# A change to a kernel

A Trainium2 kernel in raw Bass. Each change is traced through the code before it is run; then its result is given, and at the end why.

## The inputs

From the reference program:

~~~python
kernel_name = 'mk_gnn_preln_d2_gnn_r64_7be0e9'
~~~

The reference program's inputs, by name, type and shape:

~~~text
x: float32 [100000, 64]
src: int32 [50000]
dst: int32 [50000]
edge_attr_16: float32 [50000, 16]
L0_gnn_W_l: float32 [64, 384]
L0_gnn_W_r: float32 [64, 384]
L0_gnn_att: float32 [6, 64]
L0_gnn_bias: float32 [64]
L1_gnn_W: float32 [80, 64]
L1_gnn_b: float32 [64]
~~~

## The kernel

This version passes the check below. Parts that the changes do not touch are left out, as marked.

~~~python
import math
from contextlib import ExitStack
import concourse.bass as bass
from concourse import mybir
F32 = mybir.dt.float32
BF16 = mybir.dt.bfloat16
I32 = mybir.dt.int32
U32 = mybir.dt.uint32
ALU = mybir.AluOpType
ACT = mybir.ActivationFunctionType
AX = mybir.AxisListType
P = 128
EPS = 1e-5
BIG = 1e30
SELU_L = 1.0507009873554805
SELU_A = 1.6732632423543772
SELU_LA = SELU_L * SELU_A
LN_EXP_SET = 6
class Chain:
    def __init__(self, eng, sem):
        self.eng, self.sem, self.start, self.n = eng, sem, 0, 0
    def turn(self, i, per_loop):
        self.start, self.n, self.per_loop = self.base + i * per_loop, 0, per_loop
    def enter(self):
        self.base = self.start + self.n
    def leave(self, turns):
        assert self.n == self.per_loop, (self.n, self.per_loop)
        self.start, self.n = self.base + turns * self.per_loop, 0
    def mark(self, ins):
        ins.then_inc(self.sem, 1)
        self.n += 1
        return self.n
    def wait(self, n):
        self.eng.wait_ge(self.sem, self.start + n)
    def step(self, ins):
        self.wait(self.mark(ins))
def gnn_program(nc, x, src, dst, edge_attr, w_l, w_r, att, bias0, w1, bias1, out):
    N, D = x.shape
    E = src.shape[0]
    H = att.shape[0]
    EW = edge_attr.shape[1]
    KW = D + EW
    CT = 4
    PER = 2 * CT
    TURNS = -(-E // (P * PER))
    T = TURNS * PER
    FULL = E // T
    REST = E - FULL * T
    HD = H * D
    NZ = HD // P
    ROWS = 8
    BLOCK = 2 * ROWS * P
    LAST = N - BLOCK
    assert (TURNS - 1) * BLOCK < N <= TURNS * BLOCK and NZ == 3 and FULL == P - 1
    h1_table = nc.dram_tensor("h1_table", (N, D), F32).ap()
    stash = nc.dram_tensor("stash", (P, T, 3 * D), F32).ap()
    x1_edges = nc.dram_tensor("x1_edges", (P, T, D), F32).ap()
    h1_edges = nc.dram_tensor("h1_edges", (P, T, D), F32).ap()
    keep = ExitStack()
    last_row = [N - 1]
    def sb(name, shape, dt=F32, ctx=keep):
        return ctx.enter_context(nc.sbuf_tensor(name, shape, dt))
    def sem(name):
        return keep.enter_context(nc.semaphore(name))
    def exists(i, c):
        return not isinstance(i, int) or 0 <= 2 * i + c < 2 * TURNS
    def ago(i, c, k):
        return i + (c - k) // 2, (c - k) % 2
    def wait_from(eng, semaphore, value):
        if not isinstance(value, int) or value > 0:
            eng.wait_ge(semaphore, value)
    def r3(ap, f):
        return ap.rearrange("p (r f) -> p r f", f=f)
    with keep:
# ... lines 75 to 112 left out
        with ExitStack() as own:
            def tmp(name, shape, dt=F32):
                return sb(name, shape, dt, own)
# ... lines 116 to 122 left out
            bidf = tmp("bidf", [P, 2])
            before = tmp("before", [P, P])
            dg = tmp("dg", [P, 2, P])
            eq = tmp("eq", [P, P])
# ... lines 127 to 132 left out
            rows_ps = own.enter_context(nc.psum_tensor("rows_ps", [P, 2, P], F32))
# ... lines 134 to 139 left out
            def _(pool):
                nc.gpsimd.memset(src_i[:, :], 0).then_inc(zeroed, 1)
                nc.gpsimd.memset(dst_i[:, :], N).then_inc(zeroed, 1)
                for t in (att_blk[:, :, :], base_w[:, :], w1_blk[:, :]):
                    nc.gpsimd.memset(t, 0.0).then_inc(zeroed, 1)
                nc.gpsimd.memset(ident[:, :], 0.0).then_inc(pooled, 1)
                nc.gpsimd.memset(before[:, :], 1.0).then_inc(pooled, 1)
                pool.wait_ge(pooled, 2)
                nc.gpsimd.affine_select(out=ident[:, :], in_=ident[:, :], compare_op=ALU.not_equal, fill=1.0,
                                        base=0, pattern=[[-1, P]], channel_multiplier=1).then_inc(pooled, 1)
                nc.gpsimd.affine_select(out=before[:, :], in_=before[:, :], compare_op=ALU.is_gt, fill=0.0,
                                        base=0, pattern=[[-1, P]], channel_multiplier=1).then_inc(pooled, 1)
            @block.sync
# ... lines 153 to 158 left out
                def load(to, what):
                    sp.dma_start(to, what).then_inc(loaded_w, 16)
                    n_w[0] += 16
# ... lines 162 to 176 left out
            def _(pe):
                pe.wait_ge(diag, 1)
                nc.tensor.matmul(rows_ps[:, :, :], ones[:, :], dg[:, :, :], start=True, stop=True).then_inc(rowed, 1)
            @block.vector
            def _(dve):
# ... lines 182 to 216 left out
                for pen, k, row, own_node in ((pen_a, 0, row_a, a), (pen_a, 1, row_b, a),
# ... lines 218 to 220 left out
                    if pen is pen_a and k == 0:
                        do.step(v.tensor_tensor(same_aa[:, :], eq[:, :], ident[:, :], ALU.subtract))
                        do.step(v.tensor_tensor(eq[:, :], eq[:, :], before[:, :], ALU.mult))
                        do.step(v.tensor_reduce(cnt[:, 0:1], eq[:, :], AX.X, ALU.add))
                    if pen is pen_b and k == 0:
# ... lines 226 to 263 left out
        with ExitStack() as own:
            def tmp(name, shape, dt=F32):
                return sb(name, shape, dt, own)
            def pair(name, shape, dt=F32):
                return [tmp(f"{name}{c}", shape, dt) for c in range(2)]
            R2 = 2 * ROWS
            idx_c = pair("idx_c", [P, CT, 2], U32)
            xe = pair("xe", [P, CT, 2, D])
            xd = pair("xd", [P, ROWS, D])
            he = pair("he", [P, CT * 2 * D])
            hd = pair("hd", [P, ROWS * D])
            h1 = pair("h1", [P, ROWS * D])
            stats = pair("stats", [P, R2, 6])
            sumq = pair("sumq", [P, R2, 2])
            diff = pair("diff", [P, R2])
            var = pair("var", [P, R2])
            lnv = pair("lnv", [P, R2])
            rstd = pair("rstd", [P, R2])
            stats1 = pair("stats1", [P, ROWS, 6])
            sumq1 = pair("sumq1", [P, ROWS, 2])
            diff1 = pair("diff1", [P, ROWS])
            var1 = pair("var1", [P, ROWS])
            lnv1 = pair("lnv1", [P, ROWS])
            rstd1 = pair("rstd1", [P, ROWS])
            xc = [tmp(f"xc{k}", [P, ROWS, D]) for k in range(4)]
            heT = pair("heT", [P, CT * P])
            hdT = pair("hdT", [P, ROWS * D])
            relu_z = pair("relu_z", [P, 2 * NZ, CT * P])
            scoreT = pair("scoreT", [P, CT * P])
            gexp = pair("gexp", [P, ROWS * D])
            grelu = pair("grelu", [P, ROWS * D])
            x1 = pair("x1", [P, ROWS, D])
            res = pair("res", [P, ROWS * D])
            def ps(name, shape):
                return own.enter_context(nc.psum_tensor(name, shape, F32))
            tr_e = ps("tr_e", [P, CT * P])
            tr_d = ps("tr_d", [P, CT * P])
            z_ps = [ps(f"z_ps{k}", [P, CT * P]) for k in range(3)]
            sc_ps = ps("sc_ps", [P, CT * P])
            sel_ps = ps("sel_ps", [P, CT, 2 * H])
            mm_d = ps("mm_d", [P, ROWS * D])
            idx_ready, gathered, x_ready, x_stashed, h_stashed, h1_stored, out_stored = (
                [sem(f"{n}{c}") for c in range(2)] for n in
                ("idx_ready", "gathered", "x_ready", "x_stashed", "h_stashed", "h1_stored", "out_stored"))
            hd_tr, hd_T, mm_ready = (
                [sem(f"{n}{layer}") for layer in range(2)] for n in ("hd_transposed", "hdT_ready", "mm_ready"))
            (mm_read, var_ready, rstd_ready, h_ready, he_tr, he_T, z_ready, relu_ready, round_ready, scoreT_ready,
             sel_ready, scores_done, gat_act, x1_ready, var1_ready,
             rstd1_ready, h1_ready, res_ready, dve_step, act_step) = (sem(n) for n in (
                 "mm_read", "var_ready", "rstd_ready", "h_ready", "he_transposed", "heT_ready", "z_ready", "relu_ready",
                 "round_ready", "scoreT_ready", "sel_ready", "scores_done",
                 "gat_act", "x1_ready", "var1_ready", "rstd1_ready", "h1_ready",
                 "res_ready", "dve_step", "act_step"))
            block = own.enter_context(nc.Block())
            LASTI = TURNS - 1
            def kth(i, c):
                return 2 * i + (c + 1)
            def nodes(i):
                return LAST if isinstance(i, int) and i == LASTI else i * BLOCK
            def dense_rows(dram, i, c):
                return dram[bass.ds(nodes(i), BLOCK), :].rearrange("(p u) f -> p u f", u=2 * ROWS)[:, c * ROWS:(c + 1) * ROWS, :]
            @block.gpsimd
            def _(pool):
                last_row[0] = pool.to_reg(N - 1)
                def gathers(i, c):
                    pool.wait_ge(idx_ready[c], 16 * (i + 1))
                    pool.sem_inc(admitted, 1)
                    for j in range(CT):
                        for s in range(2):
                            nc.gpsimd.indirect_dma_start(
                                xe[c][:, j, s, :], None, x,
                                bass.IndirectOffsetOnAxis(ap=idx_c[c][:, j, s:s + 1], axis=0),
                                bounds_check=last_row[0], oob_is_err=False).then_inc(gathered[c], 16)
                for c in range(2):
                    gathers(0, c)
                with pool.Fori(1, TURNS) as i:
                    for c in range(2):
                        pool.wait_ge(h_ready, 2 * i + (c - 1))
                        pool.wait_ge(x_stashed[c], 16 * i)
                        gathers(i, c)
            @block.sync
            def _(sp):
                def load_idx(i, c):
                    sp.dma_start(idx_c[c][:, :, :], gather_idx[:, bass.ds(i * PER + CT * c, CT), :]).then_inc(idx_ready[c], 16)
                def load_x(i, c):
                    sp.dma_start(xd[c][:, :, :], dense_rows(x, i, c)).then_inc(x_ready[c], 16)
                def stashes(i, c):
                    sp.wait_ge(h_ready, kth(i, c))
                    sp.dma_start(stash[:, bass.ds(i * PER + CT * c, CT), 0:2 * D], r3(he[c][:, :], 2 * D)).then_inc(h_stashed[c], 16)
                    sp.dma_start(stash[:, bass.ds(i * PER + CT * c, CT), 2 * D:3 * D], xe[c][:, :, 1, :]).then_inc(x_stashed[c], 16)
                def store(i, c, ready, dram, rows, stored):
                    sp.wait_ge(ready, kth(i, c))
                    if isinstance(i, int) and i == LASTI:
                        for k in range(2):
                            sp.wait_ge(stored[k], 16 * LASTI)
                    sp.dma_start(dense_rows(dram, i, c), r3(rows[c][:, :], D)).then_inc(stored[c], 16)
                def turn(i):
                    for c in range(2):
                        j, d = ago(i, c, -3)
                        if exists(j, d):
                            wait_from(sp, gathered[d], 32 * CT * j)
                            load_idx(j, d)
                        if exists(*ago(i, c, 2)):
                            store(i - 1, c, res_ready, out, res, out_stored)
                        if exists(*ago(i, c, -2)):
                            sp.wait_ge(x1_ready, kth(i, c))
                            load_x(i + 1, c)
                        if exists(*ago(i, c, -1)):
                            stashes(*ago(i, c, -1))
                        if exists(*ago(i, c, 1)):
                            store(*ago(i, c, 1), h1_ready, h1_table, h1, h1_stored)
                for c in range(2):
                    load_idx(0, c)
                    load_x(0, c)
                wait_from(sp, gathered[0], 32 * CT)
                load_idx(1, 0)
                stashes(0, 0)
                turn(0)
                with sp.Fori(1, LASTI - 1) as i:
                    turn(i)
                turn(LASTI - 1)
                turn(LASTI)
                turn(TURNS)
                for c in range(2):
                    for s in (x_stashed, h_stashed, h1_stored, out_stored):
                        sp.wait_ge(s[c], 16 * TURNS)
            @block.tensor
            def _(pe):
                t = nc.tensor
                def transpose_e(i, c):
                    pe.wait_ge(h_ready, kth(i, c))
                    wait_from(pe, he_T, 2 * i + c)
                    for j in range(CT):
                        ins = t.transpose(tr_e[:, j * P:(j + 1) * P], he[c][:, j * P:(j + 1) * P], ident[:, :])
                    ins.then_inc(he_tr, 1)
                def before_this(i, c, layer, done):
                    if layer == 0:
                        wait_from(pe, done[1], 2 * i + (c - 2))
                    elif exists(*ago(i, c, -2)):
                        pe.wait_ge(done[0], 2 * i + (c + 3))
                    else:
                        pe.wait_ge(done[0], 2 * TURNS)
                def transpose_d(i, c, layer):
                    if layer == 0:
                        pe.wait_ge(h_ready, kth(i, c))
                    else:
                        pe.wait_ge(h1_ready, kth(i, c))
                    before_this(i, c, layer, hd_T)
                    h = (hd, h1)[layer][c]
                    for j in range(ROWS // 2):
                        ins = t.transpose(tr_d[:, j * P:(j + 1) * P], h[:, j * P:(j + 1) * P], ident[:, :])
                    ins.then_inc(hd_tr[layer], 1)
                def dense_mm(i, c, layer):
                    pe.wait_ge(hd_T[layer], kth(i, c))
                    before_this(i, c, layer, (mm_read, res_ready))
                    t.matmul(mm_d[:, :], ones16[:, :], bias_parts[:, layer, :], start=True, stop=False)
                    for j in range(ROWS // 2):
                        ins = t.matmul(mm_d[:, j * P:(j + 1) * P], hdT[c][:, j * P:(j + 1) * P],
                                       (mean_blk, w1_blk)[layer][:, :], start=False, stop=(j == ROWS // 2 - 1))
                    ins.then_inc(mm_ready[layer], 1)
                ORDER = [(0, 0), (0, 2), (1, 0), (1, 2), (0, 1), (1, 1)]
                def project(i, c, part):
                    if part == 0:
                        pe.wait_ge(he_T, kth(i, c))
                    for n in range(3 * part, 3 * part + 3):
                        kind, z = ORDER[n]
                        pe.wait_ge(relu_ready, 12 * i + 6 * c + n + 1)
                        t.matmul(z_ps[n % 3][:, :], (w_edge, w_self)[kind][:, z * P:(z + 1) * P], heT[c][:, :],
                                 start=True, stop=True).then_inc(z_ready, 1)
                def rounds(i, c):
                    pe.wait_ge(relu_ready, 12 * i + 6 * c + 6 + 3)
                    for g, (n, z) in enumerate(((0, 0), (1, 2), (2, 0), (3, 2))):
                        t.matmul(sc_ps[32 * g:32 * g + 32, :], att_blk[:, z, :], relu_z[c][:, n, :], start=True, stop=False)
                    t.matmul(sc_ps[0:32, :], att_blk[:, 1, :], relu_z[c][:, 4, :], start=False, stop=True)
                    t.matmul(sc_ps[32:64, :], lin_e[:, :], heT[c][:, :], start=False, stop=True)
                    t.matmul(sc_ps[64:96, :], att_blk[:, 1, :], relu_z[c][:, 5, :], start=False, stop=True)
                    t.matmul(sc_ps[96:128, :], lin_s[:, :], heT[c][:, :], start=False, stop=True).then_inc(round_ready, 1)
                def select_scores(i, c):
                    pe.wait_ge(scoreT_ready, kth(i, c))
                    wait_from(pe, scores_done, 2 * i + c)
                    for j in range(CT):
                        ins = t.matmul(sel_ps[:, j, :], scoreT[c][:, j * P:(j + 1) * P], select[:, :], start=True, stop=True)
                    ins.then_inc(sel_ready, 1)
                def turn(i):
                    for c in range(2):
                        now, previous, older = (exists(*ago(i, c, k)) for k in range(3))
                        if now:
                            transpose_d(i, c, 0)
                            transpose_e(i, c)
                        if previous:
                            rounds(*ago(i, c, 1))
                        if now:
                            project(i, c, 0)
                            dense_mm(i, c, 0)
                        if older:
                            transpose_d(i - 1, c, 1)
                        if now:
                            project(i, c, 1)
                        if previous:
                            select_scores(*ago(i, c, 1))
                        if older:
                            dense_mm(i - 1, c, 1)
                turn(0)
                with pe.Fori(1, TURNS) as i:
                    turn(i)
                turn(TURNS)
            @block.scalar
            def _(act):
                a = nc.scalar
                own_step = Chain(act, act_step)
                def rstds(i, c, layer):
                    v, l, r = ((var, lnv, rstd), (var1, lnv1, rstd1))[layer]
                    act.wait_ge((var_ready, var1_ready)[layer], kth(i, c))
                    n = own_step.mark(a.activation(l[c][:, :], v[c][:, :], ACT.Ln, bias=eps[:, :], scale=1.0 / D))
                    own_step.wait(n)
                    a.activation(r[c][:, :], l[c][:, :], ACT.Exp, scale=-0.5).then_inc((rstd_ready, rstd1_ready)[layer], 1)
                def copy_e(i, c):
                    act.wait_ge(he_tr, kth(i, c))
                    a.activation(heT[c][:, :], tr_e[:, :], ACT.Copy).then_inc(he_T, 1)
                def copy_d(i, c, layer):
                    act.wait_ge(hd_tr[layer], kth(i, c))
                    a.activation(hdT[c][:, :], tr_d[:, :], ACT.Copy).then_inc(hd_T[layer], 1)
                def relus(i, c, which):
                    for n in which:
                        act.wait_ge(z_ready, 12 * i + 6 * c + n + 1)
                        a.activation(relu_z[c][:, n, :], z_ps[n % 3][:, :], ACT.Relu, scale=0.8).then_inc(relu_ready, 1)
                def copy_scores(i, c):
                    act.wait_ge(round_ready, kth(i, c))
                    a.activation(scoreT[c][:, :], sc_ps[:, :], ACT.Copy).then_inc(scoreT_ready, 1)
                def selu_parts(i, c):
                    act.wait_ge(mm_ready[0], kth(i, c))
                    a.activation(grelu[c][:, :], mm_d[:, :], ACT.Relu, scale=SELU_L).then_inc(gat_act, 1)
                    a.activation(gexp[c][:, :], mm_d[:, :], ACT.Exp, bias=log_la[:, :]).then_inc(mm_read, 1)
                def turn(i):
                    for c in range(2):
                        now, previous, following = exists(i, c), exists(*ago(i, c, 1)), exists(*ago(i, c, -1))
                        if now:
                            copy_d(i, c, 0)
                            copy_e(i, c)
                        if previous:
                            copy_scores(*ago(i, c, 1))
                        if now:
                            relus(i, c, (0, 1, 2))
                            selu_parts(i, c)
                        if exists(*ago(i, c, 2)):
                            copy_d(i - 1, c, 1)
                        if now:
                            relus(i, c, (3, 4))
                        if following:
                            rstds(*ago(i, c, -1), 0)
                        if now:
                            relus(i, c, (5,))
                        if previous:
                            rstds(*ago(i, c, 1), 1)
                act.add_instruction(mybir.InstLoadActFuncSet(
                    name=nc.get_next_instruction_name(), act_func_set_id=LN_EXP_SET, ins=[], outs=[]))
                act.sem_inc(relu_ready, 3)
                rstds(0, 0, 0)
                turn(0)
                own_step.enter()
                with act.Fori(1, LASTI) as i:
                    own_step.turn(i - 1, 4)
                    turn(i)
                own_step.leave(LASTI - 1)
                turn(LASTI)
                turn(TURNS)
            @block.vector
            def _(dve):
                v = nc.vector
                do = Chain(dve, dve_step)
                def mid(ap):
                    return ap.unsqueeze(2).to_broadcast([P, ROWS, D])
                def centre(to, sq, rows):
                    return do.mark(v.scalar_tensor_tensor(to, mid(sq), -0.5, rows, ALU.mult, ALU.add))
                def scale(to, cen, r):
                    return v.scalar_tensor_tensor(to, cen, 0.0, mid(r), ALU.max, ALU.mult)
                def halves(st, sq, df):
                    do.wait(do.n)
                    nd = do.mark(v.tensor_tensor(df[:, :], st[:, :, 1], st[:, :, 4], ALU.subtract))
                    do.mark(v.tensor_tensor(sq[:, :, :], st[:, :, 1:3], st[:, :, 4:6], ALU.add))
                    return nd
                def between(nd, df, va):
                    do.wait(nd)
                    return do.mark(v.scalar_tensor_tensor(va[:, :], df[:, :], D / 4.0, df[:, :], ALU.mult, ALU.mult))
                def total(n, sq, va, signal):
                    do.wait(n)
                    v.tensor_tensor(va[:, :], va[:, :], sq[:, :, 1], ALU.add).then_inc(signal, 1)
                def dense_stats(i, c):
                    dve.wait_ge(x_ready[c], 16 * (i + 1))
                    for r in range(ROWS):
                        v.bn_stats(stats[c][:, r, :], xd[c][:, r, :])
                def edge_stats(i, c):
                    dve.wait_ge(gathered[c], 32 * CT * (i + 1))
                    for r in range(ROWS):
                        ins = v.bn_stats(stats[c][:, ROWS + r, :], xe[c][:, r // 2, r % 2, :])
                    do.mark(ins)
                    return halves(stats[c], sumq[c], diff[c])
                def norm_between(i, c, nd):
                    n = between(nd, diff[c], var[c])
                    wait_from(dve, h_ready, 2 * i + c)
                    do.wait(n - 1)
                    nx = centre(xc[0][:, :, :], sumq[c][:, 0:ROWS, 0], xd[c][:, :, :])
                    total(n, sumq[c], var[c], var_ready)
                    centre(xc[1][:, :, :], sumq[c][:, ROWS:R2, 0], xe[c][:, :, :, :].rearrange("p j s f -> p (j s) f"))
                    return nx
                def norm_dense(i, c, nx):
                    do.wait(nx)
                    dve.wait_ge(rstd_ready, kth(i, c))
                    scale(r3(hd[c][:, :], D), xc[0][:, :, :], rstd[c][:, 0:ROWS])
                def norm_edges(i, c, nx):
                    do.wait(nx + 1)
                    wait_from(dve, h_stashed[c], 16 * i)
                    scale(r3(he[c][:, :], D), xc[1][:, :, :], rstd[c][:, ROWS:R2]).then_inc(h_ready, 1)
                def residual(i, c):
                    dve.wait_ge(gat_act, kth(i, c))
                    return do.mark(v.scalar_tensor_tensor(xc[2][:, :, :], xd[c][:, :, :], -SELU_LA, r3(grelu[c][:, :], D), ALU.add, ALU.add))
                def add_selu(i, c, n):
                    do.wait(n)
                    dve.wait_ge(mm_read, kth(i, c))
                    wait_from(dve, res_ready, 2 * i + (c - 1))
                    v.scalar_tensor_tensor(x1[c][:, :, :], r3(gexp[c][:, :], D), SELU_LA, xc[2][:, :, :], ALU.min, ALU.add).then_inc(x1_ready, 1)
                def x1_stats(i, c):
                    dve.wait_ge(x1_ready, kth(i, c))
                    for r in range(ROWS):
                        ins = v.bn_stats(stats1[c][:, r, :], x1[c][:, r, :])
                    do.mark(ins)
                    return halves(stats1[c], sumq1[c], diff1[c])
                def norm1_between(i, c, nd):
                    n = between(nd, diff1[c], var1[c])
                    do.wait(nd + 1)
                    wait_from(dve, h1_ready, 2 * i + c)
                    centre(xc[3][:, :, :], sumq1[c][:, :, 0], x1[c][:, :, :])
                    total(n, sumq1[c], var1[c], var1_ready)
                def norm1_apply(i, c):
                    do.wait(do.n)
                    dve.wait_ge(rstd1_ready, kth(i, c))
                    wait_from(dve, h1_stored[c], 16 * i)
                    scale(r3(h1[c][:, :], D), xc[3][:, :, :], rstd1[c][:, :]).then_inc(h1_ready, 1)
                def keep_scores(i, c):
                    dve.wait_ge(sel_ready, kth(i, c))
                    v.tensor_copy(scores[:, :, bass.ds(i * PER + CT * c, CT)].rearrange("p g t -> p t g"), sel_ps[:, :, :]).then_inc(scores_done, 1)
                def dense_out(i, c):
                    dve.wait_ge(mm_ready[1], kth(i, c))
                    wait_from(dve, out_stored[c], 16 * i)
                    v.scalar_tensor_tensor(r3(res[c][:, :], D), r3(mm_d[:, :], D), 0.0, x1[c][:, :, :], ALU.max, ALU.add).then_inc(res_ready, 1)
                def turn(i):
                    for c in range(2):
                        now, previous, following = exists(i, c), exists(*ago(i, c, 1)), exists(*ago(i, c, -1))
                        before, after = ago(i, c, 1), ago(i, c, -1)
                        if following:
                            dense_stats(*after)
                            nd = edge_stats(*after)
                        if previous:
                            keep_scores(*before)
                        if following:
                            nx = norm_between(*after, nd)
                        if now:
                            n = residual(i, c)
                        if following:
                            norm_dense(*after, nx)
                        if exists(*ago(i, c, 2)):
                            dense_out(i - 1, c)
                        if now:
                            add_selu(i, c, n)
                        if following:
                            norm_edges(*after, nx)
                        if previous:
                            norm1_apply(*before)
                        if now:
                            norm1_between(i, c, x1_stats(i, c))
                dense_stats(0, 0)
                nx = norm_between(0, 0, edge_stats(0, 0))
                norm_dense(0, 0, nx)
                norm_edges(0, 0, nx)
                turn(0)
                do.enter()
                with dve.Fori(1, LASTI) as i:
                    do.turn(i - 1, 24)
                    turn(i)
                do.leave(LASTI - 1)
                turn(LASTI)
                turn(TURNS)
        with ExitStack() as own:
            def tmp(name, shape, dt=F32):
                return sb(name, shape, dt, own)
            HT = H * T
            pen_same = tmp("pen_same", [P, H, T])
            pen_next = tmp("pen_next", [P, H, T])
            one_same = tmp("one_same", [P, H, T])
            one_next = tmp("one_next", [P, H, T])
            pen_first = tmp("pen_first", [P, T])
            pen_last = tmp("pen_last", [P, T])
            top = tmp("top", [P, H, T])
            fwd = tmp("fwd", [P, H, T])
            bwd = tmp("bwd", [P, H, T])
            ends = tmp("ends", [P, 2, H])
            spread = tmp("spread", [P, 2 * H, P])
            cand = tmp("cand", [P, 2, H, P])
            best2 = tmp("best2", [P, 2, H])
            border_best = tmp("border_best", [P, 2, H])
            border_more = tmp("border_more", [P, 2, H])
            spread_ps = own.enter_context(nc.psum_tensor("spread_ps", [P, 4, 4, P], F32))
            sums_ps = own.enter_context(nc.psum_tensor("sums_ps", [P, 2, H], F32))
            step, spread_ready, rows_ready, shifted, exp_ready, ends_ready, sums_ready = (
                sem(n) for n in ("softmax_step", "spread_ready", "best_rows_ready", "shifted", "exp_ready",
                                 "ends_ready", "border_sums_ready"))
            block = own.enter_context(nc.Block())
            def flat(t):
                return t[:, :, :].rearrange("p h t -> p (h t)")
            def back(t):
                return flat(t)[:, ::-1]
            @block.tensor
            def _(pe):
                pe.wait_ge(spread_ready, 1)
                for k in range(3):
                    ins = nc.tensor.matmul(spread_ps[:, k, :, :], ones[:, :], spread[:, 4 * k:4 * k + 4, :], start=True, stop=True)
                ins.then_inc(rows_ready, 1)
                pe.wait_ge(ends_ready, 1)
                for k, (from_first, from_last) in enumerate(((same_aa, same_ba), (same_ab, same_bb))):
                    nc.tensor.matmul(sums_ps[:, k, :], from_first[:, :], ends[:, 0, :], start=True, stop=False)
                    ins = nc.tensor.matmul(sums_ps[:, k, :], from_last[:, :], ends[:, 1, :], start=False, stop=True)
                ins.then_inc(sums_ready, 1)
            @block.scalar
            def _(act):
                act.wait_ge(shifted, 1)
                nc.scalar.activation(scores[:, :, :], scores[:, :, :], ACT.Exp).then_inc(exp_ready, 1)
            @block.vector
            def _(dve):
                v = nc.vector
                do = Chain(dve, step)
                def heads(ap):
                    return ap.unsqueeze(1).to_broadcast([P, H, T])
                edge_s, self_s = scores[:, 0:H, :], scores[:, H:2 * H, :]
                v.tensor_scalar(pen_same[:, :, :], heads(masks[:, :, 0]), 1.0, BIG, ALU.subtract, ALU.mult)
                v.tensor_scalar(pen_next[:, :, :], heads(same_next[:, :]), 1.0, BIG, ALU.subtract, ALU.mult)
                v.tensor_copy(one_same[:, :, :], heads(masks[:, :, 0]))
                v.tensor_copy(one_next[:, :, :], heads(same_next[:, :]))
                v.tensor_scalar(pen_first[:, :], is_first[:, :], 1.0, BIG, ALU.subtract, ALU.mult)
                v.tensor_scalar(pen_last[:, :], is_last[:, :], 1.0, BIG, ALU.subtract, ALU.mult)
                do.step(v.tensor_tensor(top[:, :, :], edge_s, self_s, ALU.max))
                v.tensor_tensor_scan(flat(fwd), flat(pen_same), flat(top), -BIG, ALU.add, ALU.max)
                do.step(v.tensor_tensor_scan(back(bwd), back(pen_next), back(top), -BIG, ALU.add, ALU.max))
                v.tensor_copy(ends[:, 0, :], bwd[:, :, 0])
                do.step(v.tensor_copy(ends[:, 1, :], fwd[:, :, T - 1]))
                v.tensor_tensor(spread[:, :, :], ident[:, :].unsqueeze(1).to_broadcast([P, 2 * H, P]),
                                ends[:, :, :].rearrange("p k h -> p (k h)").unsqueeze(2).to_broadcast([P, 2 * H, P]),
                                ALU.mult).then_inc(spread_ready, 1)
                do.step(v.tensor_tensor(top[:, :, :], fwd[:, :, :], bwd[:, :, :], ALU.max))
                dve.wait_ge(rows_ready, 1)
                for k, pen in enumerate((pen_a, pen_b)):
                    for piece in range(2):
                        for h in range(H):
                            row = piece * H + h
                            ins = v.tensor_tensor(cand[:, piece, h, :], spread_ps[:, row // 4, row % 4, :], pen[:, piece, :], ALU.add)
                    do.step(ins)
                    do.step(v.tensor_reduce(best2[:, :, :], cand[:, :, :, :], AX.X, ALU.max))
                    do.step(v.tensor_tensor(border_best[:, k, :], best2[:, 0, :], best2[:, 1, :], ALU.max))
                for k, pen in enumerate((pen_first, pen_last)):
                    for h in range(H):
                        ins = v.scalar_tensor_tensor(top[:, h, :], pen[:, :], border_best[:, k, h:h + 1], top[:, h, :], ALU.add, ALU.max)
                    do.step(ins)
                v.tensor_tensor(edge_s, edge_s, top[:, :, :], ALU.subtract)
                v.tensor_tensor(self_s, self_s, top[:, :, :], ALU.subtract).then_inc(shifted, 1)
                dve.wait_ge(exp_ready, 1)
                v.tensor_tensor_scan(flat(fwd), flat(one_same), edge_s.rearrange("p h t -> p (h t)"), 0.0, ALU.mult, ALU.add)
                do.step(v.tensor_tensor_scan(back(bwd), back(one_next), edge_s.rearrange("p h t -> p (h t)")[:, ::-1], 0.0, ALU.mult, ALU.add))
                v.tensor_copy(ends[:, 0, :], bwd[:, :, 0])
                v.tensor_copy(ends[:, 1, :], fwd[:, :, T - 1]).then_inc(ends_ready, 1)
                do.step(v.tensor_tensor(top[:, :, :], fwd[:, :, :], bwd[:, :, :], ALU.add))
                do.step(v.tensor_tensor(top[:, :, :], top[:, :, :], edge_s, ALU.subtract))
                do.step(v.tensor_tensor(top[:, :, :], top[:, :, :], self_s, ALU.add))
                dve.wait_ge(sums_ready, 1)
                do.step(v.tensor_copy(border_more[:, :, :], sums_ps[:, :, :]))
                for k, mask in enumerate((is_first, is_last)):
                    for h in range(H):
                        ins = v.scalar_tensor_tensor(top[:, h, :], mask[:, :], border_more[:, k, h:h + 1], top[:, h, :], ALU.mult, ALU.add)
                    do.step(ins)
                do.step(v.tensor_scalar(top[:, :, :], top[:, :, :], 1e-16, None, ALU.add))
                do.step(v.reciprocal(top[:, :, :], top[:, :, :]))
                do.step(v.tensor_tensor(alpha[:, :, :].rearrange("p t h -> p h t"), edge_s, top[:, :, :], ALU.mult))
        with ExitStack() as own:
            def tmp(name, shape, dt=F32):
                return sb(name, shape, dt, own)
            def pair(name, shape, dt=F32):
                return [tmp(f"m_{name}{c}", shape, dt) for c in range(2)]
            hrow = pair("hrow", [P, CT, 3 * D])
            xrow = pair("xrow", [P, CT, D])
            idx_c = pair("idx", [P, CT], U32)
            mask_c = pair("mask", [P, CT, 2])
            hdiff = pair("hdiff", [P, CT, D])
            wdiff = pair("wdiff", [P, CT, H, D])
            parts = pair("parts", [P, (NZ + 1) * P])
            run = pair("run", [P, CT, D])
            gat = pair("gat", [P, CT, D])
            gexp = pair("gexp", [P, CT, D])
            grelu = pair("grelu", [P, CT, D])
            half = tmp("m_half", [P, CT, D])
            cen = tmp("m_cen", [P, CT, D])
            border = tmp("m_border", [P, 2, D])
            x1 = pair("x1", [P, CT, D])
            stats = pair("stats", [P, CT, 6])
            sumq = pair("sumq", [P, CT, 2])
            diff = pair("diff", [P, CT])
            sqd = pair("sqd", [P, CT])
            var = pair("var", [P, CT])
            lnv = pair("lnv", [P, CT])
            rstd = pair("rstd", [P, CT])
            h1 = pair("h1", [P, CT, D])
            tr = [own.enter_context(nc.psum_tensor(f"m_tr{k}", [P, (NZ + 1) * P], F32)) for k in range(2)]
            mm = [own.enter_context(nc.psum_tensor(f"m_mm{k}", [P, CT, 2, D], F32)) for k in range(2)]
            ext_ps = own.enter_context(nc.psum_tensor("m_ext", [P, 2, D], F32))
# ... lines 775 to 783 left out
            def kth(i, c):
                return 2 * i + (c + 1)
            def cols(i, c):
                return bass.ds(i * PER + CT * c, CT)
            def scatter(table, idx, rows_ap, done):
                nc.gpsimd.indirect_dma_start(table, bass.IndirectOffsetOnAxis(ap=idx, axis=0), rows_ap, None,
                                             bounds_check=last_row[0], oob_is_err=False).then_inc(done, 16)
            @block.gpsimd
            def _(pool):
# ... lines 793 to 813 left out
                def load_h(i, c):
                    sp.dma_start(hrow[c][:, :, 0:2 * D], stash[:, cols(i, c), 0:2 * D]).then_inc(hrow_ready[c], 16)
                def load_x(i, c):
                    sp.dma_start(xrow[c][:, :, :], stash[:, cols(i, c), 2 * D:3 * D]).then_inc(xrow_ready[c], 16)
                def load_idx(i, c):
                    sp.dma_start(idx_c[c][:, :], scatter_idx[:, cols(i, c)]).then_inc(sidx_ready[c], 16)
                def store_x1(i, c):
                    sp.wait_ge(x1_ready, kth(i, c))
                    sp.dma_start(x1_edges[:, cols(i, c), :], x1[c][:, :, :]).then_inc(x1_stored[c], 16)
                def store_h1(i, c):
                    sp.wait_ge(h1_ready, kth(i, c))
                    sp.dma_start(h1_edges[:, cols(i, c), :], h1[c][:, :, :]).then_inc(h1_stored[c], 16)
# ... lines 826 to 859 left out
                def transposes(i, n):
                    c, j = divmod(n, CT)
                    if j == 0:
                        pe.wait_ge(hrow_ready[c], 16 * (i + 1))
                        pe.wait_ge(wdiff_ready, kth(i, c))
                    wd = wdiff[c][:, j, :, :].rearrange("p h f -> p (h f)")
                    for z in range(NZ):
                        t.transpose(tr[n % 2][:, z * P:(z + 1) * P], wd[:, z * P:(z + 1) * P], ident[:, :])
                    t.transpose(tr[n % 2][:, NZ * P:], hrow[c][:, j, D:3 * D], ident[:, :]).then_inc(tr_ready, 1)
                def products(i, n):
                    c, j = divmod(n, CT)
                    pe.wait_ge(parts_ready, 8 * i + n + 1)
                    for z in range(NZ):
                        t.matmul(mm[c][:, j, 0, :], parts[n % 2][:, z * P:(z + 1) * P], w_msg[:, z, :],
                                 start=(z == 0), stop=(z == NZ - 1))
                    t.matmul(mm[c][:, j, 1, :], parts[n % 2][:, NZ * P:], base_w[:, :],
                             start=True, stop=True).then_inc(mm_ready, 1)
                pe.wait_ge(row_consts, 4)
                def turn(i, first=False):
                    for n in range(PER):
                        transposes(i, n)
                        if n:
                            products(i, n - 1)
                        elif not first:
                            products(i - 1, PER - 1)
# ... lines 885 to 900 left out
            def _(act):
                a = nc.scalar
                own_step = Chain(act, act_step)
                def copies(i, n):
                    act.wait_ge(tr_ready, 8 * i + n + 1)
                    a.activation(parts[n % 2][:, :], tr[n % 2][:, :], ACT.Copy).then_inc(parts_ready, 1)
                def selu_parts(i, c, k=CT):
                    act.wait_ge(gat_ready, kth(i, c))
                    a.activation(gexp[c][:, 0:k, :], gat[c][:, 0:k, :], ACT.Exp).then_inc(gat_act, 1)
                    a.activation(grelu[c][:, 0:k, :], gat[c][:, 0:k, :], ACT.Relu, scale=SELU_L).then_inc(gat_act, 1)
                def rstds(i, c, k=CT):
                    act.wait_ge(var_ready, kth(i, c))
                    own_step.step(a.activation(lnv[c][:, 0:k], var[c][:, 0:k], ACT.Ln, bias=eps[:, :], scale=1.0 / D))
                    a.activation(rstd[c][:, 0:k], lnv[c][:, 0:k], ACT.Exp, scale=-0.5).then_inc(rstd_ready, 1)
                def turn(i):
                    for c in range(2):
                        if exists(i, c):
                            copies(i, CT * c)
                        if exists(*ago(i, c, 2)):
                            rstds(*ago(i, c, 2))
                        if exists(i, c):
                            copies(i, CT * c + 1)
# ... lines 923 to 937 left out
                selu_parts(TURNS, 0, 2)
                rstds(TURNS, 0, 2)
            @block.vector
            def _(dve):
                v = nc.vector
                do = Chain(dve, dve_step)
                def mid(ap, k):
                    return ap.unsqueeze(2).to_broadcast([P, k, D])
                def weigh(i, c):
                    dve.wait_ge(hrow_ready[c], 16 * (i + 1))
                    n = do.mark(v.tensor_tensor(hdiff[c][:, :, :], hrow[c][:, :, 0:D], hrow[c][:, :, D:2 * D], ALU.subtract))
                    wait_from(dve, gat_ready, 2 * i + (c - 1))
                    do.mark(v.tensor_copy(mask_c[c][:, :, :], masks[:, cols(i, c), :]))
                    do.wait(n)
                    v.tensor_tensor(wdiff[c][:, :, :, :], hdiff[c][:, :, :].unsqueeze(2).to_broadcast([P, CT, H, D]),
                                    alpha[:, cols(i, c), :].unsqueeze(3).to_broadcast([P, CT, H, D]), ALU.mult).then_inc(wdiff_ready, 1)
                def running_sums(i, c):
                    do.wait(do.n)
                    dve.wait_ge(mm_ready, 8 * i + CT * (c + 1))
                    for j in range(CT):
                        before = run[c][:, j - 1, :] if j else run[1 - c][:, CT - 1, :]
                        if j:
                            do.wait(do.n - 1)
                        do.mark(v.scalar_tensor_tensor(run[c][:, j, :], before, mask_c[c][:, j, 0:1], mm[c][:, j, 0, :], ALU.mult, ALU.add))
                        if j:
                            do.wait(do.n - 1)
# ... lines 964 to 966 left out
                def selu_residual(i, c, x1_to, k=CT):
# ... lines 968 to 983 left out
                    st, sq, df, dd, va = stats[c][:, 0:k, :], sumq[c][:, 0:k, :], diff[c][:, 0:k], sqd[c][:, 0:k], var[c][:, 0:k]
                    nd = do.mark(v.tensor_tensor(df, st[:, :, 1], st[:, :, 4], ALU.subtract))
                    do.mark(v.tensor_tensor(sq, st[:, :, 1:3], st[:, :, 4:6], ALU.add))
                    do.wait(nd)
                    do.step(v.scalar_tensor_tensor(dd, df, D / 4.0, df, ALU.mult, ALU.mult))
                    v.tensor_tensor(va, dd, sq[:, :, 1], ALU.add).then_inc(var_ready, 1)
                def apply(i, c, x1_from, h1_to, k=CT):
                    wait_from(dve, h1_ready, 2 * i + c)
                    n = do.mark(v.scalar_tensor_tensor(cen[:, 0:k, :], mid(sumq[c][:, 0:k, 0], k), -0.5, x1_from, ALU.mult, ALU.add))
                    do.wait(n)
                    dve.wait_ge(rstd_ready, kth(i, c))
                    if k == CT:
                        wait_from(dve, scattered[c], 16 * CT * i)
                        wait_from(dve, h1_stored[c], 16 * i)
                    v.scalar_tensor_tensor(h1_to, cen[:, 0:k, :], 0.0, mid(rstd[c][:, 0:k], k), ALU.max, ALU.mult).then_inc(h1_ready, 1)
                def turn(i):
                    for c in range(2):
                        if exists(*ago(i, c, 1)):
                            running_sums(*ago(i, c, 1))
                        if exists(*ago(i, c, 2)):
                            apply(i - 1, c, x1[c][:, :, :], h1[c][:, :, :])
                        if exists(*ago(i, c, -1)):
                            weigh(*ago(i, c, -1))
                        if exists(*ago(i, c, 1)):
                            j, d = ago(i, c, 1)
                            selu_residual(j, d, x1[d][:, :, :])
# ... lines 1010 to 1025 left out
        with ExitStack() as own:
            def tmp(name, shape, dt=F32):
                return sb(name, shape, dt, own)
            def pair(name, shape, dt=F32):
                return [tmp(f"n_{name}{c}", shape, dt) for c in range(2)]
# ... lines 1031 to 1043 left out
            tr_g = [own.enter_context(nc.psum_tensor(f"n_trg{k}", [KW, CT * P], F32)) for k in range(2)]
            tr_h = [own.enter_context(nc.psum_tensor(f"n_trh{k}", [P, CT * D], F32)) for k in range(2)]
            mm = [own.enter_context(nc.psum_tensor(f"n_mm{k}", [P, 2, CT, D], F32)) for k in range(2)]
            ext_ps = own.enter_context(nc.psum_tensor("n_ext", [P, 2, D], F32))
# ... lines 1048 to 1057 left out
                def gathers(i, c):
                    pool.wait_ge(gidx_ready[c], 16 * (i + 1))
                    pool.sem_inc(admitted, 1)
                    for j in range(CT):
                        nc.gpsimd.indirect_dma_start(
                            grow[c][:, j, 0:D], None, h1_table,
                            bass.IndirectOffsetOnAxis(ap=gidx[c][:, j, 0:1], axis=0),
                            bounds_check=last_row[0], oob_is_err=False).then_inc(gathered[c], 16)
                def scatters(i, c):
                    pool.wait_ge(sidx_ready[c], 16 * (i + 1))
                    pool.wait_ge(res_ready, kth(i, c))
                    pool.sem_inc(admitted, 1)
                    for j in range(CT):
                        scatter(out, sidx[c][:, j:j + 1], res[c][:, j, :], scattered[c])
# ... lines 1072 to 1087 left out
            def _(sp):
                def load_gidx(i, c):
                    sp.dma_start(gidx[c][:, :, :], gather_idx[:, cols(i, c), :]).then_inc(gidx_ready[c], 16)
                def load_sidx(i, c):
                    sp.dma_start(sidx[c][:, :], scatter_idx[:, cols(i, c)]).then_inc(sidx_ready[c], 16)
                def load_attr(i, c):
                    sp.dma_start(grow[c][0:FULL, :, D:KW], ea_p[:, cols(i, c), :]).then_inc(attr_ready[c], 16)
                    lo = i * PER + CT * c
                    start = lo * 1 if isinstance(i, int) else lo
                    sp.dma_start(grow[c][FULL:P, :, D:KW],
                                 edge_attr[bass.ds(start + FULL * T, CT), :].rearrange("(p t) w -> p t w", p=1)).then_inc(attr_ready[c], 16)
                def load_rows(i, c):
                    sp.dma_start(r3(hrow[c][:, :], D), h1_edges[:, cols(i, c), :]).then_inc(rows_ready[c], 16)
                    sp.dma_start(xrow[c][:, :, :], x1_edges[:, cols(i, c), :]).then_inc(rows_ready[c], 16)
                REAL = REST // PER
                assert REST % PER == 0
                def load_attr_full(i, c):
                    sp.dma_start(grow[c][0:FULL, :, D:KW], ea_p[:, cols(i, c), :]).then_inc(attr_ready[c], 16)
# ... lines 1106 to 1128 left out
            def _(pe):
                t = nc.tensor
                def products_h(lhs, ps, pairs):
                    for j in range(pairs):
                        ins = t.matmul(ps[:, 1, 2 * j:2 * j + 2, :], lhs[:, j * P:(j + 1) * P], w1_blk[:, :], start=True, stop=True)
                    return ins
# ... lines 1135 to 1150 left out
                REAL = REST // PER
# ... lines 1152 to 1164 left out
            def _(act):
                a = nc.scalar
                with act.Fori(0, TURNS) as i:
                    for c in range(2):
                        act.wait_ge(tr_ready, kth(i, c))
                        act.wait_ge(mm_ready, 2 * i + c)
                        a.activation(growT[c][:, :], tr_g[c][:, :], ACT.Copy).then_inc(copied, 1)
                        a.activation(hrowT[c][:, :], tr_h[c][:, :], ACT.Copy).then_inc(copied, 1)
                act.wait_ge(tr_ready, 2 * TURNS + 1)
                act.wait_ge(mm_ready, 2 * TURNS)
                a.activation(hrowT[0][:, 0:P], tr_h[0][:, 0:P], ACT.Copy).then_inc(copied, 1)
            @block.vector
            def _(dve):
                v = nc.vector
                do = Chain(dve, dve_step)
                def close(pre_ap, sum_ap, h_ap, x_ap, res_ap, k):
                    dve.wait_ge(res_ready_now[0], res_ready_now[1])
                    v.tensor_tensor(pre_ap, sum_ap, h_ap, ALU.add).then_inc(sum_ready, 1)
                    dve.wait_ge(sum_ready, res_ready_now[1] + 1)
                    do.step(v.tensor_tensor(pre_ap, pre_ap, bias1_b[:, :].unsqueeze(1).to_broadcast([P, k, D]), ALU.add))
                    v.scalar_tensor_tensor(res_ap, pre_ap, 0.0, x_ap, ALU.max, ALU.add).then_inc(res_ready, 1)
# ... lines 1186 to 1188 left out
                with dve.Fori(0, TURNS) as i:
                    do.turn(i, 2 * (2 * CT + 2))
                    for c in range(2):
                        do.step(v.tensor_copy(mask_c[c][:, :, :], masks[:, cols(i, c), :]))
                        dve.wait_ge(mm_ready, kth(i, c))
                        for j in range(CT):
                            before = run[c][:, j - 1, :] if j else run[1 - c][:, CT - 1, :]
                            if j:
                                do.wait(do.n - 1)
                            do.mark(v.scalar_tensor_tensor(run[c][:, j, :], before, mask_c[c][:, j, 0:1], mm[c][:, 0, j, :], ALU.mult, ALU.add))
                            if j:
                                do.wait(do.n - 1)
# ... lines 1201 to 1213 left out
def kernel(x, src, dst, edge_attr_16, L0_gnn_W_l, L0_gnn_W_r, L0_gnn_att, L0_gnn_bias, L1_gnn_W, L1_gnn_b):
# ... lines 1215 to 1221 left out
    for name, a in named.items():
        a = np.ascontiguousarray(a)
        arrays[f"in_{name}"] = a
        args[name] = nc.dram_tensor(f"in_{name}", a.shape, mybir.dt.from_np(a.dtype), kind="ExternalInput").ap()
    out = nc.dram_tensor("out_x", tuple(x.shape), F32, kind="ExternalOutput").ap()
# ... lines 1227 to 1230 left out
~~~

## The check

Each version is built for the chip and then run in the instruction-level simulator with its race detector on. The run must end, and the outputs must be finite and agree with the reference within bounds. A version can fail by a data race, a semaphore race, a deadlock, NaN or inf, wrong values, a read of memory that it has not written, or a refusal by the build. The simulator fills memory that was never written with NaN and refuses most reads of bytes that still belong to an earlier tile.

## Change 1, to the kernel above

~~~diff
--- before.py
+++ after.py
@@ -504,6 +504,9 @@
                             copy_scores(*ago(i, c, 1))
                         if now:
                             relus(i, c, (0, 1, 2))
+                        if previous:
+                            rstds(*ago(i, c, 1), 1)
+                        if now:
                             selu_parts(i, c)
                         if exists(*ago(i, c, 2)):
                             copy_d(i - 1, c, 1)
@@ -513,8 +516,6 @@
                             rstds(*ago(i, c, -1), 0)
                         if now:
                             relus(i, c, (5,))
-                        if previous:
-                            rstds(*ago(i, c, 1), 1)
                 act.add_instruction(mybir.InstLoadActFuncSet(
                     name=nc.get_next_instruction_name(), act_func_set_id=LN_EXP_SET, ins=[], outs=[]))
                 act.sem_inc(relu_ready, 3)
@@ -612,24 +613,20 @@
                         before, after = ago(i, c, 1), ago(i, c, -1)
                         if following:
                             dense_stats(*after)
-                            nd = edge_stats(*after)
+                            nx = norm_between(*after, edge_stats(*after))
+                        if previous:
+                            norm1_apply(*before)
+                        if following:
+                            norm_dense(*after, nx)
+                            norm_edges(*after, nx)
+                        if now:
+                            n = residual(i, c)
                         if previous:
                             keep_scores(*before)
-                        if following:
-                            nx = norm_between(*after, nd)
-                        if now:
-                            n = residual(i, c)
-                        if following:
-                            norm_dense(*after, nx)
                         if exists(*ago(i, c, 2)):
                             dense_out(i - 1, c)
                         if now:
                             add_selu(i, c, n)
-                        if following:
-                            norm_edges(*after, nx)
-                        if previous:
-                            norm1_apply(*before)
-                        if now:
                             norm1_between(i, c, x1_stats(i, c))
                 dense_stats(0, 0)
                 nx = norm_between(0, 0, edge_stats(0, 0))
~~~

### Trace

1. Hunks.
- Scalar `turn`, first hunk: `rstds(*ago(i, c, 1), 1)` now stands between `relus(i, c, (0, 1, 2))` and `selu_parts`. It touches `var1_ready`, `rstd1_ready`, `lnv1`, `rstd1`, `act_step`.
- Scalar `turn`, second hunk: the same call leaves the end of the slot.
- Vector `turn`: the new order is `dense_stats`, `edge_stats`, `norm_between`, `norm1_apply`, `norm_dense`, `norm_edges`, `residual`, `keep_scores`, `dense_out`, `add_selu`, `x1_stats`, `norm1_between`. It touches `dve_step`, `rstd_ready`, `rstd1_ready`, `h_ready`, `h1_ready`, `sel_ready`, `mm_ready`, `xc`.

2. Notation: slot s = 2i + c, and `kth` is s + 1. `ago(i, c, 1)` is chunk s-1, and `ago(i, c, -1)` is chunk s+1. The Trainium skill, "PSUM — Partial Sum Buffer", gives the ScalarE and VectorE queues as strict FIFO and has matmuls start in program order. A blocked wait therefore holds everything behind it on that engine.

3. Chain counts on VectorE. Marks per slot: `edge_stats` 3, `norm_between` 3, `residual` 1, `x1_stats` 3, `norm1_between` 2, total 12. Two slots give 24, which matches `do.turn(i - 1, 24)`. ScalarE still has two `rstds` marks per slot, so 4 per turn matches `own_step.turn(i - 1, 4)`. The assert in `leave` holds and the build is not refused there.

4. Slot 0 on VectorE. `norm_between(chunk 1)` raises `var_ready` to 2. `norm_dense` then waits on `dve.wait_ge(rstd_ready, kth(i, c))` = 2, which `rstds(chunk 1, 0)` supplies in ScalarE slot 0. Before that call ScalarE runs `copy_d`, `copy_e`, relus 0 to 2, `selu_parts(0)` and relus 3 and 4. Their producers in PE slot 0 need `h_ready` ≥ 1, given by the prologue. `before_this` for layer 0 computes `2 * i + (c - 2)` = -2, so it is skipped. Slot 0 completes with `h_ready` = 2 and `var1_ready` = 1.

5. Slot 1. ScalarE runs `rstds(chunk 0, 1)`, which needs `var1_ready` ≥ 1, already met. `rstd1_ready` becomes 1 and VectorE `norm1_apply(0)` raises `h1_ready` to 1. `norm_dense(2)` needs `rstd_ready` ≥ 3 from ScalarE slot 1. `older` is false and the layer 0 wait is -1, so nothing on PE depends on later VectorE work. `keep_scores(0)` gets `sel_ready` = 1 from PE slot 1. This slot also completes.

6. Slot 2 (i = 1, c = 0, inside the loops). Does `norm_dense(3)` wait on something that sits behind it on VectorE? It needs `rstd_ready` ≥ 4, from `rstds(chunk 3, 0)` in ScalarE slot 2. Ahead of that call stand, among others:
- `selu_parts(2)`, with `mm_ready[0]` ≥ 3. `dense_mm(2, layer 0)` waits on `res_ready` ≥ `2 * i + (c - 2)` = 0, which is met.
- `copy_d(chunk 0, 1)`, with `hd_tr[1]` ≥ 1. `transpose_d` needs `h1_ready` ≥ 1 and `hd_T[0]` ≥ 3, both met.
- relus 3 and 4, fed by `project(2, 1)`.

`rstd_ready` reaches 4. PE then runs `dense_mm(chunk 0, 1)` once `mm_read` ≥ 3, and VectorE `dense_out(0)` raises `res_ready` to 1.

7. Slot 3 and the general slot s. `dense_mm(s, 0)` needs `res_ready` ≥ s-2, which comes from `dense_out(s-3)` in VectorE slot s-1, an earlier slot. `rstds(s-1, 1)` needs `var1_ready` ≥ s from the end of VectorE slot s-1. PE slot s needs `h_ready` ≥ s+1 from slot s-1, and `select_scores(s-1)` needs `scores_done` ≥ s-1 from slot s-1. Every edge from VectorE to PE points one slot back. Within a slot, only `var_ready` feeds ScalarE, and it is raised before `norm_dense`. The compute engines form no cycle.

8. The DMA waits.
- `edge_stats(s+1)` needs the gathers, which need `x_stashed` of chunk s-1 (SP slot s-2) and `load_idx(s+1)` (SP slot s-2).
- `dense_stats(s+1)` needs `load_x(s+1)` in SP slot s-1, after `x1_ready` ≥ s from VectorE slot s-1.
- `norm1_apply(s-1)` waits on `h1_stored` of chunk s-3 (SP slot s-2), and `dense_out(s-2)` waits on `out_stored` of chunk s-4 (SP slot s-2).

All of these point backward. In tail slots 2·TURNS and 2·TURNS+1, `norm1_apply(last)` gets its `rstds` because `previous` is true.

9. Same-engine reads after writes. `norm_between` returns nx, and the second `centre` is mark nx+1. `norm1_apply` opens with `do.wait(do.n)`, which covers the `xc[3]` centre of slot s-1. That mark is either counted in `do.n` or lies below `self.start` after `do.turn`. In the tail, `leave` sets n = 0 and the wait targets the full count. `norm_edges` keeps `do.wait(nx + 1)`.

10. Does the earlier `norm1_apply(s-1)` overwrite `h1[c]` while PE still reads chunk s-3? That read is `transpose_d(s-3, 1)` in PE slot s-1. VectorE slot s-1 ran `dense_out(s-3)` with `dve.wait_ge(mm_ready[1], kth(i, c))`, which `dense_mm(s-3, 1)` raises after waiting on `hd_T[1]`. The overwrite is ordered.

11. The `hd` and `he` writes for chunk s+1 follow the PE transposes of chunk s-1. `rstd_ready` ≥ s+2 comes from ScalarE slot s, after the copies that waited on `hd_tr` and `he_tr`. `rstd1[c]` is rewritten only after `var1_ready`, which is raised after the previous `norm1_apply` and behind later waits on `dve_step`. The `xc[3]` rewrite keeps `wait_from(dve, h1_ready, 2 * i + c)`. The rewrite of `xc[2]` by `residual(s)` follows `add_selu(s-1)`, whose `x1_ready` was awaited in `x1_stats`.

12. Weighing. The counts agree, no wait closes a cycle, and each moved access has an ordering line. The riskiest new access is the earlier write of `h1[c]`, closed by the `mm_ready[1]` wait in `dense_out` and by `h1_stored`. The forecast is a pass.

Verdict before the run: it passes the check (chance of passing: 82 in 100).

### Result

The version failed with a data race.

~~~text
PsumBankConflict: PSUM bank conflict (core 0): PE WRITE(mm_d) and the earlier DVE READ(mm_d) both use PSUM bank 7, partitions 0-31, and nothing orders them: the earlier instruction is DVE instruction #4207 and engine PE is only synchronized with DVE instructions through #4205.
Prior Instruction I-1618 : DVE TensorScalarPtr wait:S[out_stored0]>=768 out=[dt.float32@res0_set:[[512, 128], [1, 512]]] in=[dt.float32@mm_d_set:[[512, 128], [1, 512]], 0, dt.float32@x10_set:[[512, 128], [1, 512]]] op0=AluOpType.max reverse0=False op1=AluOpType.add reverse1=False apply_transpose=False is_tensor_scalar_addr=False is_scalar_tensor_tensor=True is_tensor_tensor_scan=False negate_second_output=False  update:S[res_ready]++1
Current Instruction I-852 :  PE Matmult wait:S[mm_read]>=98 out=[dt.float32@mm_d_set:[[512, 128], [1, 512]]] in=[dt.bfloat16@bias_parts_set+512:[[1024, 96], [1, 512]], dt.bfloat16@ones16_set:[[128, 96], [1, 128]]] start_tensor_calc=True stop_tensor_calc=False tile_size=(128, 128) tile_position=(0, 0) 
~~~

## Trying a fix

PE's write of `mm_d` waits on `mm_read` ≥ 98, the tail branch `2 * TURNS`, so TURNS is 49. DVE's earlier read waits on `out_stored0` ≥ 768 = 16·48: `dense_out` of chunk 96, in slot 98. The write is `dense_mm(97, 1)` in slot 99. Its `hd_T[1]` wait reaches back through `transpose_d` to `h1_ready` ≥ 98, raised by `norm1_apply(97)`. That call used to follow `dense_out(96)`; the change moved it before, so PE knows #4205 while the read is #4207. Slot 99 has no dense product of layer 0, whose `res_ready` wait orders such reads in earlier slots. Chunk 96 is still ordered through `var1_ready`. A repair must order `dense_out(k-1)` before `dense_mm(k, 1)`; the tail branch supplies it without moving `norm1_apply` back.

~~~diff
--- before.py
+++ after.py
@@ -404,4 +404,5 @@
                     else:
                         pe.wait_ge(done[0], 2 * TURNS)
+                        pe.wait_ge(done[1], 2 * i + c)
                 def transpose_d(i, c, layer):
                     if layer == 0:
~~~

For chunk 97 the new wait is `res_ready` ≥ 97, reached by `dense_out(96)`, which needs only PE work of slot 98. For chunk 96 it is `res_ready` ≥ 96, from slot 97, so neither closes a cycle. `transpose_d` also waits on `hd_T[1]` ≥ 96 and 97, raised by copies from the slot before. No chain count or memory changes. The failure came near the end of the phase, so little of the phase remains unchecked; left-out lines carry the residual risk. Chance of passing: 92 in 100.

The patched version passed the check.

The run confirms that the added `res_ready` wait closes the race; it was not run on a chip. The patch cures the fault and gives up only the unordered overlap. The forecast's claim that `dense_out(96)` "needs only PE work of slot 98" is false: it also waits on `out_stored[0]` and stands behind `norm1_apply(97)`, which needs ScalarE. The wait for chunk 96 and both `hd_T[1]` waits repeat existing order. Layer 1 of `dense_mm` alone would be a narrower place.

## Why change 1 failed

The rule comes from the Trainium skill, "PSUM — Partial Sum Buffer": two engines on one bank and quadrant at once raise an error and give wrong data. A chip is therefore exposed too (not run). Before the change, the tail read was protected only indirectly, by VectorE's program order ahead of the `h1_ready` increment. The tail branch of `before_this` covered only ScalarE's reads.

The trace in hindsight. No step listed the writers and readers of `mm_d`, and step 1 did not name it although `dense_out` changed places with `norm1_apply`. Step 7 used the wait "`dense_mm(s, 0)` needs `res_ready` ≥ s-2" only to rule out a cycle, and only for the general slot. Step 8 reached the tail but checked progress alone: "`norm1_apply(last)` gets its `rstds` because `previous` is true". It also names both tail slots, but `previous` is true only in slot 2·TURNS; in slot 2·TURNS+1 it points at chunk 98, which does not exist.

The printed `turn` on PE shows that with `now` false two layer 1 `dense_mm` calls follow each other. Asking which wait put the second one after the VectorE read of the first one's result would have exposed the gap.

Step 12's claim "each moved access has an ordering line" is false for this read. The mark counts in step 3 hold.

To carry over. When the stages of a software-pipelined engine loop are reordered, list the writers and readers of each shared tensor, in PSUM or SBUF, in the peeled tail turns as well. A skipped stage takes its waits with it, and the remaining order may rest only on where a semaphore increment stood in the old sequence.
